# A change to a kernel

A Trainium2 kernel in raw Bass. Each change is traced through the code before it is run; then its result is given, and at the end why.

## The inputs

From the reference program:

~~~python
kernel_name = 'mk_conv_seq_d2_conv_nchw128_54ff0b'
~~~

The reference program's inputs, by name, type and shape:

~~~text
x: float32 [8, 128, 64, 64]
L0_conv_qkv_w: float32 [384, 128]
L0_conv_proj_w: float32 [128, 128]
L0_conv_attn_gn_g: float32 [128]
L0_conv_attn_gn_b: float32 [128]
L0_conv_he_dw_w: float32 [384, 1, 3, 3]
L0_conv_he_gn1_g: float32 [384]
L0_conv_he_gn1_b: float32 [384]
L0_conv_he_pw_w: float32 [384, 384]
L0_conv_he_gn2_g: float32 [384]
L0_conv_he_gn2_b: float32 [384]
L0_conv_alpha: float32 [1]
L0_conv_ffn_w1: float32 [256, 128]
L0_conv_ffn_gn1_g: float32 [256]
L0_conv_ffn_gn1_b: float32 [256]
L0_conv_ffn_w2: float32 [128, 256]
L0_conv_ffn_gn2_g: float32 [128]
L0_conv_ffn_gn2_b: float32 [128]
L1_conv_Wq: float32 [16, 128]
L1_conv_bq: float32 [16]
L1_conv_Wk: float32 [16, 128]
L1_conv_bk: float32 [16]
L1_conv_Wv: float32 [128, 128]
L1_conv_bv: float32 [128]
L1_conv_Wo: float32 [128, 128]
L1_conv_bo: float32 [128]
L1_conv_gamma: float32 [1]
~~~

## The kernel

This version passes the check below. Parts that the changes do not touch are left out, as marked.

~~~python
import concourse.bass as bass
from concourse import mybir
from contextlib import ExitStack
import numpy as np
from collections import namedtuple
B, C, H, W = 8, 128, 64, 64
N1 = H * W
HH = H // 2
N0 = HH * HH
NH, HD = 8, 16
KEEP = N0 // 2
NT = N0 // 128
PAIRS = NH // 2
R = 16
MT1 = N1 // 128
NCH = N1 // 512
TERMS = [(0, 0), (0, 1), (1, 0), (1, 1), (0, 2), (2, 0)]
KS = 16 * len(TERMS)
KA = KS + 3
# ... lines 20 to 25 stand in the diff
ON_ACT = [split() for h in range(NH)]
ON_DVE = [[[[i for i in range(4 * g, 4 * g + 4) if i not in c[g]] for g in range(2)] for c in ON_ACT[h]] for h in range(NH)]
def running(tables):
    n, upto = 0, {}
    for h in range(NH):
        for k in range(COUNTS):
            for g in range(2):
                n += len(tables[h][k][g])
                upto[h, k, g] = n
    return upto, n
ACT_UPTO, ACT_ALL = running(ON_ACT)
DVE_UPTO, DVE_ALL = running(ON_DVE)
V_AG, V_AB, V_H1G, V_H1B, V_H2G, V_H2B, V_F1G, V_F1B, V_F2G, V_F2B = 0, 1, 2, 5, 8, 11, 14, 16, 18, 19
V_BQK, V_BV, V_BO, V_ALPHA, V_GAMMA, NVEC = 20, 21, 22, 23, 24, 25
# ... lines 40 to 43 left out
GN_IND = [0, 1, 1, 4, 0]
Norm = namedtuple("Norm", "fin per at sem bank bn mv st gg gv sc sh sm")
class Chain:
# ... lines 47 to 55 left out
    def step(self):
        self.n += 1
        self.eng.sem_inc(self.sem, 1)
    def link(self, ins):
        self.did(ins)
        self.wait()
# ... lines 62 to 64 left out
def dwt_attention_kernel(nc, x, qkvT, projT, dw, pwT, w1T, w2T, qk1T, wv, woT, vec, cst, cstT, out,
                         images=B, taps=None):
    fp32, bf16, u32 = mybir.dt.float32, mybir.dt.bfloat16, mybir.dt.uint32
    ALU, ACT, AX = mybir.AluOpType, mybir.ActivationFunctionType, mybir.AxisListType
    ctx = ExitStack()
    with ctx:
# ... lines 71 to 74 left out
        scr0 = nc.dram_tensor("scr0", [2, NH, len(TERMS), HD, N0], bf16, kind="Internal").ap()
        scr1 = nc.dram_tensor("scr1", [3, 128, N0], bf16, kind="Internal").ap()
        scrL = nc.dram_tensor("scrL", [3, 128, N0], fp32, kind="Internal").ap()
        scrX = nc.dram_tensor("scrX", [B, 128, N1], fp32, kind="Internal").ap()
        scrO = nc.dram_tensor("scrO", [NH, HD, N0], fp32, kind="Internal").ap()
        scrD = nc.dram_tensor("scrD", [NH, N0], fp32, kind="Internal").ap()
# ... lines 81 to 86 left out
        w_qk1 = sb("w_qk1", [128, 32])
        w_vo = sb("w_vo", [128, 128])
        vecs = sb("vecs", [128, NVEC])
# ... lines 90 to 97 left out
        mhalf = sb("mhalf", [128, 128])
        arena = sb("arena", [128, 2 * NT, N0])
        work = sb("work", [128, 14, N0])
# ... lines 101 to 104 left out
        ON = sb("ON", [128, 4, 128])
# ... lines 106 to 108 left out
        VT = sb("VT", [128, NT, NH, HD + 1])
# ... lines 110 to 130 left out
        MK = sb("MK", [128, 2, NT], u32)
# ... lines 132 to 135 left out
        SSM = sb("SSM", [128, 128])
        RN = sb("RN", [128, 128])
# ... lines 138 to 156 left out
        def units(a, n):
            return flat[:, a * N0:(a + n) * N0]
        def places(a, n):
            return shelf[:, a * N0:(a + n) * N0]
        JA, JD = work[:, 12:14, :], work[:, 2:4, :]
# ... lines 162 to 165 left out
        JDu = JD.bitcast(u32)
        Xin, DW = places(0, 4), work[:, 4:6, :]
        SQ, RE = places(0, 2), places(0, 2).rearrange("p (k c) -> p k c", c=128)
        DN, Y = work[:, 0:3, :], work[:, 3:6, :]
        PT = places(6, 3).bitcast(bf16).rearrange("p (a n) -> p a n", a=3)
        LL, QK = places(9, 1), places(10, 2)
        w_v, w_oT = arena[:, 0, 0:128], arena[:, 0, 128:256]
        XQ, DL, GA = units(0, 4), arena[:, 4:7, :], units(7, 1)
        DL0, X1 = units(4, 1), units(12, 4)
        OC, OB = units(5, 1), units(6, 1)
        HF = units(4, 8).rearrange("p (o n) -> p o n", o=2)
        F2 = HF[:, 1, :]
        Q1 = units(8, 1)
        PT1 = units(9, 2).bitcast(bf16)[:, 0:3 * N0].rearrange("p (a n) -> p a n", a=3)
        PS = ctx.enter_context(nc.psum_tensor("PS", [128, 8, 512], fp32))
        def bank2(k):
            return PS[:, 2 * k:2 * k + 2, :].rearrange("p a n -> p (a n)")
        def sumcell(l1):
            return PS[0:1, 0, 0:1] if l1 else PS[0:1, 4, 0:1]
        def turncell(l1):
            return PS[0:24, 1, 0:128] if l1 else PS[0:24, 4, 128:256]
        def maxbank(c, k, both):
            if not both:
                return 4 if k % 2 == 0 else 7
            return 6 if c == 0 and k % 2 else 4
        def pairbanks(k, both):
            return 2 if both or k % 2 == 0 else 0
        def scores(h, i):
            return arena[:, (h % 2) * NT + i, :]
        def qp(h):
# ... lines 196 to 202 stand in the diff
        s = {n: sem("s_" + n) for n in names}
        block = ctx.enter_context(nc.Block())
        @block.sync
        def _(sp):
            def load_x(b, part):
                sp.dma_start(Xin[:, 2 * N0 * part:2 * N0 * part + 2 * N0],
                             x[bass.ds(b, 1), :, 2 * N0 * part:2 * N0 * part + 2 * N0].rearrange("a c n -> c (a n)")).then_inc(s["xin"], 16)
            def load_parts(b):
                sp.wait_ge(s["pv"], b * (NH * NT) + (NH - 1) * NT)
                for o in range(3):
                    sp.dma_start(DL[:, o, :], scrL[o]).then_inc(s["dld"], 16)
                sp.dma_start(XQ, x[bass.ds(b, 1)].rearrange("a c n -> c (a n)")).then_inc(s["xl"], 16)
            def load_head(h):
                done = s["hq%d" % (h % 3)]
                for w in range(2):
                    sp.dma_start(QK0[0:KS, h % 3, w, :], scr0[w, h].rearrange("j d n -> (j d) n")).then_inc(done, 16)
            def store_planes(n, t, made):
                sp.wait_ge(s[made], (n + 1) * 2)
                for j, pair in enumerate(TERMS):
                    for w in range(2):
                        if pair[w] == t:
                            sp.dma_start(scr0[w, :, j, :, :], PT[:, t, w * N0:w * N0 + N0]).then_inc(s["scrw"], 16)
            def load_done(b, first):
# ... lines 226 to 236 left out
                sp.dma_start(OB[rows],
                             scrD[heads].unsqueeze(1).to_broadcast([NH - 1 if first else 1, HD, N0])).then_inc(s["ol"], 16)
# ... lines 239 to 270 left out
            def slots(b, l0, l1, more=True):
# ... lines 272 to 285 left out
                for h in range(-1, NH + 1):
                    if l0 and h == NH - 1:
                        load_parts(b)
                        if more:
                            sp.wait_ge(s["dls"], (b + 1) * 48)
                            sp.sem_inc(s["free"], 1)
                            load_x(b + 1, 0)
                    if head(h):
                        sp.wait_ge(s["tpt"], b * NH + h + 1)
                        for p in range(3):
                            sp.dma_start(QK0[KS + p:KS + p + 1, h % 3, 0:1, :].rearrange("p h (i n) -> p (h i) n", n=128),
                                         TPT[8 * p:8 * p + 8, h % 2, :]).then_inc(s["qt"], 16)
# ... lines 298 to 310 left out
                    if l0 and h == NH - 1:
                        sp.wait_ge(s["xg"], (b + 1) * 4)
                        sp.sem_inc(s["free"], 1)
# ... lines 314 to 316 left out
            def between(f, n, fin, opn):
                if fin:
                    load_done(f, False)
                if opn:
                    store_planes(n, 0, "p0")
                    store_planes(n, 1, "p1")
                    store_planes(n, 2, "p2")
                    sp.wait_ge(s["vt"], (n + 1) * 2)
                    sp.sem_inc(s["free"], 1)
                    sp.wait_ge(s["scrw"], (n + 1) * 192)
                    for h in range(3):
                        load_head(h)
                if fin:
# ... lines 330 to 338 left out
                    sp.dma_start(scrX[bass.ds(f, 1)].rearrange("a c n -> c (a n)"), X1).then_inc(s["xs"], 16)
# ... lines 340 to 343 left out
            for dst, src in ((w_qkv, qkvT), (w_proj, projT), (w_dw, dw), (w_pw, pwT), (w_1, w1T), (w_2, w2T),
                             (w_qk1, qk1T), (w_v, wv), (w_oT, woT), (vecs, vec), (cons, cst), (indT, cstT)):
# ... lines 346 to 363 left out
        def _(pe):
            mm = nc.tensor.matmul
            def slots(b, l0, l1):
# ... lines 367 to 371 left out
                def score(h, i):
                    if not head(h):
                        return
                    if i >= 1 or h >= 1 and not l1:
                        pe.wait_ge(s["eva"], (b * NH + h) * NT + i)
                    elif h == 0:
                        pe.wait_ge(s["vt"], (b + 1) * 2)
                        pe.wait_ge(s["qn"], (b + 1) * 4)
                        pe.wait_ge(s["kon"], b + 1)
                        need(pe, s["q1c"], b)
                    elif h == 1:
                        pe.wait_ge(s["eva"], (b * NH + h) * NT)
# ... lines 384 to 387 left out
                    for c in range(2):
                        last = mm(PS[:, c, :], qp(h)[0:KS, 128 * i:128 * i + 128], kp(h)[0:KS, 512 * c:512 * c + 512],
                                  start=True, stop=True)
                    last.then_inc(s["S"], 1)
                def found_sum(h):
# ... lines 393 to 395 left out
                    if l1 and h + 1 < NH:
                        pe.wait_ge(s["eva"], (b * NH + h + 2) * NT)
                    elif l1:
                        pe.wait_ge(s["p"], (b * NH + h) * NT)
                    mm(sumcell(l1), FOUND[:, h % 2, :], mhalf[:, 0:1], start=True, stop=True).then_inc(s["fsum"], 1)
                def turn(h):
                    if not head(h):
                        return
                    pe.wait_ge(s["tp"], b * NH + h + 1)
                    mm(turncell(l1), TP[:, h % 2].rearrange("p a i -> p (a i)"), identb[:, :],
                       start=True, stop=True).then_inc(s["tt"], 1)
                def score_t(h, mt):
# ... lines 408 to 411 left out
                    else:
                        pe.wait_ge(s["qt"], (b * NH + h + 1) * 48)
                    for c in range(2):
                        last = mm(PS[:, c if l1 else 2 + c, :], kp(h)[0:KA, 128 * mt:128 * mt + 128], qp(h)[0:KA, 512 * c:512 * c + 512],
                                  start=True, stop=True)
                    last.then_inc(s["st"], 1)
                def weigh(h, mt):
# ... lines 419 to 423 left out
                    for q in range(4):
                        last = mm(PS[32 * q:32 * q + HD + 1, 7, 0:256], VT[:, mt, h, :],
                                  scores(h, mt)[:, 256 * q:256 * q + 256], start=(mt == 0), stop=(mt == NT - 1),
                                  tile_position=(0, 32 * q))
                    last.then_inc(s["pv"], 1)
                def maxima(c, k):
# ... lines 430 to 447 left out
                    mm(PS[:, maxbank(c, k, l0), :], QP1[0:KS, c * 512 + 128 * i:c * 512 + 128 * i + 128], KP1[0:KS, 512 * w:512 * w + 512],
                       start=True, stop=True).then_inc(s["m"], 1)
                def maxrow(c):
# ... lines 451 to 453 left out
                    mm(PS[0:12, 4, 0:128], MP[:, :, :].rearrange("p a i -> p (a i)"), identb[:, :],
                       start=True, stop=True).then_inc(s["mt"], 1)
                def l1_score(j, k):
# ... lines 457 to 461 left out
                    for t in range(2):
                        mt = 2 * k + t
                        last = mm(PS[:, pairbanks(k, l0) + t, :], KP1[0:KA, 128 * mt:128 * mt + 128], QP1[0:KA, j * 512:j * 512 + 512],
                                  start=True, stop=True)
                    last.then_inc(s["st1"], 1)
                def l1_weigh(j, k, halves=(0, 1)):
# ... lines 468 to 475 left out
                    for t in halves:
                        mt = 2 * k + t
                        for i in range(4):
                            last = mm(PS[:, 5 + i // 2, 136 * (i % 2):136 * (i % 2) + 129],
                                      P1[:, (16 * j + k) % 3, t, 128 * i:128 * i + 128], V1[:, mt, :],
                                      start=(mt == 0 and i % 2 == 0), stop=(mt == MT1 - 1), skip_group_check=True)
                    if halves[-1] == 1:
                        last.then_inc(s["pv1"], 1)
                def l1_turn(j):
# ... lines 485 to 488 left out
                    for i in range(4):
                        last = mm(PS[:, 4, 128 * i:128 * i + 128], ON[:, i, :], ident, start=True, stop=True)
                    last.then_inc(s["nt"], 1)
# ... lines 492 to 662 left out
            def between(f, n, fin, opn):
                def proj(h):
# ... lines 665 to 667 left out
                    mm(PS[:, h, :], w_proj[:, :], OC[:, 512 * h:512 * h + 512], start=True, stop=True).then_inc(s["pj"], 1)
                def group(g):
                    N = NORM[g]
# ... lines 671 to 678 left out
                    for k in range(GN_BLK[g]):
                        last = mm(PS[0:32, N.bank, 0:2], inds[:, GN_IND[g] + k, :], N.st[:, k, :], start=(k == 0),
                                  stop=(k == GN_BLK[g] - 1))
                    last.then_inc(s[N.sem + "2"], 1)
                def ungroup(g):
                    N = NORM[g]
# ... lines 685 to 688 left out
                    for k in range(GN_BLK[g]):
                        last = mm(PS[:, N.bank, 8 + 2 * k:10 + 2 * k], indT[:, GN_IND[g] + k, :], N.gg[:, :], start=True, stop=True)
                    last.then_inc(s[N.sem + "5"], 1)
                def ffn1(k):
# ... lines 693 to 699 left out
                    mm(PS[:, k % 4, :], w_1[:, 128 * o:128 * o + 128], X1[:, 512 * ch:512 * ch + 512],
                       start=True, stop=True).then_inc(s["f1"], 1)
                def ffn2(ch):
                    if not fin:
                        return
                    pe.wait_ge(s["ge"], f * 8 + 2 * (ch // 2) + 2)
                    if ch >= 4:
                        pe.wait_ge(s["f2c"], f * 8 + ch - 3)
                    for o in range(2):
                        last = mm(PS[:, ch % 4, :], w_2[:, o, :], HF[:, o, 512 * ch:512 * ch + 512], start=(o == 0), stop=(o == 1))
                    last.then_inc(s["f2"], 1)
                def qk1():
                    if not fin:
                        return
# ... lines 714 to 727 stand in the diff
                        last = mm(PS[:, 2 + k % 2, 128 * m:128 * m + 128], X1[:, 128 * mt:128 * mt + 128], w_vo[:, :],
                                  start=True, stop=True)
                    last.then_inc(s["v1p"], 1)
                def qk0(i):
                    if not opn:
                        return
                    g, h = divmod(i, 2)
                    if i == 0:
                        pe.wait_ge(s["ll"], n + 1)
                        need(pe, s["qn"], n * 4)
                        if fin:
                            pe.wait_ge(s["y1"], f * NCH + 2)
                    else:
                        pe.wait_ge(s["sq"], n * 4 + i)
                    if i == 1:
                        pe.wait_ge(s["vt"], n * 2 + 1)
                    mm(PS[:, 4, :], w_qkv[:, 128 * g:128 * g + 128], LL[:, 512 * h:512 * h + 512], start=True, stop=True)\
                        .then_inc(s["qk"], 1)
                def squares():
                    if not opn:
                        return
                    pe.wait_ge(s["sq"], n * 4 + 4)
                    for nt in range(NT):
                        for g in range(2):
                            k = nt * 2 + g
                            last = mm(PS[:, 4, 8 * k:8 * k + 8], SQ[:, g * N0 + nt * 128:g * N0 + nt * 128 + 128], headind,
                                      start=True, stop=True)
                    last.then_inc(s["ss"], 1)
                def values0(h):
                    if not opn:
                        return
                    pe.wait_ge(s["ll"], n + 1)
                    if h == 0:
                        pe.wait_ge(s["sq"], n * 4 + 1)
                    else:
                        pe.wait_ge(s["ssm"], n + 1)
                    for m in range(4):
                        mt = 4 * h + m
                        last = mm(PS[:, 4, m * 128:m * 128 + 128], LL[:, mt * 128:mt * 128 + 128], w_qkv[:, 256:384],
                                  start=True, stop=True)
                    last.then_inc(s["v"], 1)
                def spread(i):
# ... lines 770 to 772 left out
                    if i == 0:
                        pe.wait_ge(s["re"], n + 1)
                        pe.wait_ge(s["vt"], n * 2 + 2)
                    else:
                        pe.wait_ge(s["qn"], n * 4 + i)
                    for m in range(4):
                        nt = 4 * h + m
                        last = mm(PS[:, 4, m * 128:m * 128 + 128], RE[:, nt * 2 + g, :], ident, start=True, stop=True)
                    last.then_inc(s["rb"], 1)
                def conv(k, h, row):
                    if not opn:
                        return
                    if row == 0:
                        pe.wait_ge(s["pad"], n * 3 + k + 1)
                        if k >= 1:
                            pe.wait_ge(s["ye"], n * (2 * NPE) + 2 * (k - 1) + h + 1)
                    for t in range(3):
                        last = mm(PS[:, 5 + h, :].rearrange("p (y x) -> p y x", x=HH), diag[:, 9 * k + 3 * row + t, :],
                                  PAD[:, k, 16 * h + row:16 * h + row + 16, t:t + HH],
                                  start=(row == 0 and t == 0), stop=(row == 2 and t == 2))
                    if row == 2:
                        last.then_inc(s["cv"], 1)
                def points(o, h):
# ... lines 796 to 802 left out
                    for k in range(3):
                        last = mm(PS[:, 5 + h, :], w_pw[:, k, 128 * o:128 * o + 128], Y[:, k, 512 * h:512 * h + 512],
                                  start=(k == 0), stop=(k == 2))
                    last.then_inc(s["pw"], 1)
# ... lines 807 to 845 left out
                ffn2(2)
                ffn2(3)
                ffn2(4)
                group(1)
                ffn2(5)
                ungroup(1)
                spread(2)
                ffn2(6)
                spread(3)
                ffn2(7)
                points(0, 0)
                group(4)
                points(0, 1)
                ungroup(4)
# ... lines 860 to 868 stand in the diff
                ungroup(2)
                values1(3)
                values1(4)
                values1(5)
                values1(6)
                values1(7)
            pe.wait_ge(s["w"], 16 * 12)
            mm(PS[:, 0, 0:128], w_v[:, :], w_oT[:, :], start=True, stop=True)
            mm(PS[:, 1, 0:1], w_oT[:, :], vecs[:, V_BV:V_BV + 1], start=True, stop=True).then_inc(s["wvo"], 1)
            pe.wait_ge(s["dset"], DSET)
            pe.wait_ge(s["dgl"], NPE)
            between(0, 0, False, True)
            slots(0, True, False)
            with pe.Fori(1, images - 1) as b:
# ... lines 883 to 889 left out
        def _(act):
            A = nc.scalar.activation
            def slots(b, l0, l1):
# ... lines 893 to 897 left out
                def evict(h, i):
# ... lines 899 to 905 left out
                    act.wait_ge(s["S"], (b * NH + h) * NT + i + 1)
                    A(scores(h, i), bank2(0), ACT.Copy, scale=0.25, accum_out=SUM[:, h % 2, i:i + 1]).then_inc(s["eva"], 1)
                def count(h, k, i):
# ... lines 909 to 913 left out
                    if m >= 2:
                        act.wait_ge(s["ca"], b * ACT_ALL + m - 1)
                    A(JKA[:, m % 2, :], scores(h, i), ACT.Sign, scale=-1.0, bias=T[:, h % 2, i:i + 1],
                      accum_out=CA[:, h % 2, i:i + 1]).then_inc(s["ca"], 1)
                def turned(h):
                    if not head(h):
                        return
                    act.wait_ge(s["tt"], b * NH + h + 1)
                    A(TPT[:, h % 2, :], turncell(l1), ACT.Copy).then_inc(s["tpt"], 1)
                def expo(h, mt):
                    if not head(h):
                        return
                    G = (b * NH + h) * NT + mt
# ... lines 927 to 929 left out
                    A(JA[:, mt % 2, :], bank2(0 if l1 else 1), ACT.Exp, scale=0.25).then_inc(s["e"], 1)
                def l1_exp(j, k):
# ... lines 932 to 936 left out
                    A(P1[:, (16 * j + k) % 3, :, :].rearrange("p t n -> p (t n)"), PS[:, u:u + 2, :].rearrange("p a n -> p (a n)"),
                      ACT.Exp, scale=0.25).then_inc(s["e1"], 1)
                def maxrow(c):
# ... lines 940 to 943 left out
                    A(MPT[:, :], PS[0:12, 4, 0:128], ACT.Copy).then_inc(s["mpt"], 1)
# ... lines 945 to 1067 left out
            def between(f, n, fin, opn):
                def band0():
# ... lines 1070 to 1072 left out
                    A(DL0, PS[:, 0:2, :].rearrange("p a n -> p (a n)"), ACT.Identity, scale=SC[:, 0:1], bias=SH[:, 0:1])\
                        .then_inc(s["dll"], 1)
                def ffn1(k):
# ... lines 1076 to 1079 left out
                    A(HF[:, o, 512 * ch:512 * ch + 512], PS[:, k % 4, :], ACT.Copy).then_inc(s["hc"], 1)
                def gelu(i):
# ... lines 1082 to 1085 left out
                    v = HF[:, o, N0 * q:N0 * q + N0]
                    A(v, v, ACT.Gelu, scale=SC[:, o:o + 1], bias=SH[:, o:o + 1]).then_inc(s["ge"], 1)
                def ffn2(ch):
                    if not fin:
                        return
                    act.wait_ge(s["f2"], f * 8 + ch + 1)
                    A(F2[:, 512 * ch:512 * ch + 512], PS[:, ch % 4, :], ACT.Copy).then_inc(s["f2c"], 1)
                def norm2(q):
                    if not fin:
                        return
                    act.wait_ge(s["gs"], f * 3 + 3)
                    v = F2[:, N0 * q:N0 * q + N0]
                    A(v, v, ACT.Identity, scale=SC[:, 0:1], bias=SH[:, 0:1]).then_inc(s["f2n"], 1)
                def qk1():
# ... lines 1100 to 1106 stand in the diff
                    if t == 0:
                        act.wait_ge(s["q1c"], f + 1)
                        A(PT1[:, 0, :], Q1, ACT.Copy).then_inc(s["p10"], 1)
                    else:
                        act.wait_ge(s["r11"], f + 1)
                        A(PT1[:, 1, :], Q1, ACT.Copy).then_inc(s["p11"], 1)
                def values1(k):
                    if not fin:
                        return
                    act.wait_ge(s["v1p"], f * 8 + k + 1)
                    A(V1[:, 4 * k:4 * k + 4, 0:128], PS[:, 2 + k % 2, :].rearrange("p (m c) -> p m c", c=128), ACT.Copy)\
                        .then_inc(s["v1c"], 1)
                def qk0(i):
                    if not opn:
# ... lines 1121 to 1123 left out
                    act.wait_ge(s["qk"], n * 4 + i + 1)
                    A(QK[:, 512 * i:512 * i + 512], PS[:, 4, :], ACT.Copy).then_inc(s["qkc"], 1)
                def square(i):
                    if not opn:
                        return
                    if i == 0:
                        act.wait_ge(s["pad"], (n + 1) * 3)
                    act.wait_ge(s["qk"], n * 4 + i + 1)
                    act.wait_ge(s["qkc"], n * 4 + i + 1)
                    A(SQ[:, 512 * i:512 * i + 512], PS[:, 4, :], ACT.Square).then_inc(s["sq"], 1)
                def values0(h):
# ... lines 1135 to 1137 left out
                    A(VT[:, 4 * h:4 * h + 4, :, 0:HD], PS[:, 4, :].rearrange("p (m h d) -> p m h d", h=NH, d=HD), ACT.Copy)\
                        .then_inc(s["vt"], 1)
                def part0(t, g):
# ... lines 1141 to 1144 left out
                    else:
                        act.wait_ge(s["r1"], n * 2 + g + 1)
                    A(PT[:, t, N0 * g:N0 * g + N0], QK[:, N0 * g:N0 * g + N0], ACT.Copy).then_inc(s["p%d" % t], 1)
                def conv(k, h):
                    if not opn:
                        return
                    if k == 0 and h == 0:
                        act.wait_ge(s["pad"], (n + 1) * 3)
                    act.wait_ge(s["cv"], n * (2 * NPE) + 2 * k + h + 1)
                    act.wait_ge(s["bc"], n * 6 + 2 * k + h + 1)
                    A(Y[:, k, 512 * h:512 * h + 512], PS[:, 5 + h, :], ACT.Copy).then_inc(s["ye"], 1)
                def silu(k):
# ... lines 1157 to 1163 left out
                    A(Y[:, k, :], Y[:, k, :], ACT.Silu, scale=SCH[:, k:k + 1], bias=SHH[:, k:k + 1]).then_inc(s["si"], 1)
                def points(o, h):
# ... lines 1166 to 1171 left out
                    A(DN[:, o, 512 * h:512 * h + 512], PS[:, 5 + h, :], ACT.Copy).then_inc(s["de"], 1)
                def band(o):
# ... lines 1174 to 1177 left out
                    A(DN[:, o, :], DN[:, o, :], ACT.Identity, scale=SCH[:, o:o + 1], bias=SHH[:, o:o + 1]).then_inc(s["dn"], 1)
# ... lines 1179 to 1222 left out
                silu(0)
                silu(1)
                silu(2)
                ffn2(6)
                ffn2(7)
                part0(0, 1)
                points(0, 0)
                part0(1, 0)
                points(0, 1)
                part0(1, 1)
                norm2(0)
                norm2(1)
                points(1, 0)
# ... lines 1236 to 1245 stand in the diff
                part1(1)
                values1(3)
                band(0)
                values1(4)
                values1(5)
                band(1)
                values1(6)
                band(2)
                values1(7)
            act.wait_ge(s["wvo"], 1)
            A(w_vo[:, :], PS[:, 0, 0:128], ACT.Copy).then_inc(s["ws"], 1)
            act.wait_ge(s["dset"], DSET)
            between(0, 0, False, True)
# ... lines 1259 to 1267 left out
        def _(dve):
            V = nc.vector
            def slots(b, l0, l1):
# ... lines 1271 to 1278 left out
                def counted(h, k, g):
                    if ON_ACT[h][k][g]:
                        dve.wait_ge(s["ca"], b * ACT_ALL + ACT_UPTO[h, k, g])
                    if ON_DVE[h][k][g]:
                        dve.wait_ge(s["cd"], b * DVE_ALL + DVE_UPTO[h, k, g])
                def centre(h, g):
                    if not head(h):
                        return
                    dve.wait_ge(s["eva"], (b * NH + h) * NT + 4 * g + 4)
                    V.tensor_scalar(T[:, h % 2, cols(g)], SUM[:, h % 2, cols(g)], 1.0 / N0, None, ALU.mult).then_inc(s["t"], 1)
                def update(h, k, g):
# ... lines 1290 to 1293 left out
                    if ON_ACT[h][k][g]:
                        V.scalar_tensor_tensor(t, CA[:, h % 2, cols(g)], -0.5 / GAIN[k], t, ALU.mult, ALU.add).then_inc(s["t"], 1)
                    else:
                        cp.link(V.scalar_tensor_tensor(t, CD[:, h % 2, cols(g)], 1.0 / GAIN[k], t, ALU.mult, ALU.add))
                        V.tensor_scalar(t, t, -KEEP / GAIN[k], None, ALU.add).then_inc(s["t"], 1)
                def count(h, k, i):
# ... lines 1300 to 1304 left out
                    if m >= 2:
                        dve.wait_ge(s["cd"], b * DVE_ALL + m - 1)
                    V.tensor_scalar(JKD[:, m % 2, :], scores(h, i), T[:, h % 2, i:i + 1], None, ALU.is_ge, ALU.add,
                                    accum_out=CD[:, h % 2, i:i + 1]).then_inc(s["cd"], 1)
                def excess(h, g):
# ... lines 1310 to 1313 left out
                    cp.link(V.tensor_scalar(e, CA[:, h % 2, cols(g)], -0.5, 0.25, ALU.mult, ALU.add))
                    cp.did(V.tensor_scalar(FL[:, h % 2, cols(g)].bitcast(u32), e.bitcast(u32), 0x80000000, 0x3FFFFFFF,
# ... lines 1316 to 1328 left out
                def flip(h, i):
# ... lines 1330 to 1333 left out
                    cp.did(V.tensor_scalar(JDu[:, c, :], JDu[:, c, :], FL[:, h % 2, i:i + 1].bitcast(u32), None, ALU.bitwise_xor))
# ... lines 1335 to 1342 left out
                def match(h):
# ... lines 1344 to 1346 left out
                    m8u = M8[:, c].rearrange("p i j -> p i j").bitcast(u32)
                    cp.wait()
                    cp.did(V.tensor_scalar(AE[:, c, :].bitcast(u32), EC[:, c, :].bitcast(u32), 0x7FFFFFFF, None, ALU.bitwise_and))
                    cp.link(V.tensor_tensor(m8u, m8u, FL[:, c, :].bitcast(u32).unsqueeze(2).to_broadcast([128, NT, 8]), ALU.bitwise_xor))
                    cp.did(V.tensor_tensor(OH[:, c], AE[:, c, :].unsqueeze(2).to_broadcast([128, NT, 8]),
                                           window.unsqueeze(1).to_broadcast([128, NT, 8]), ALU.subtract))
                    cp.link(V.tensor_tensor(PM[:, c, :, 1:8], M8[:, c, :, 0:7], M8[:, c, :, 1:8], ALU.add))
                    cp.link(V.tensor_tensor(OH[:, c], OH[:, c], OH[:, c], ALU.mult))
                    cp.link(V.tensor_scalar(OH[:, c], OH[:, c], 0.25, None, ALU.is_lt))
                    V.tensor_reduce(FOUND[:, c, :], OH[:, c], AX.XY, ALU.add).then_inc(s["fnd"], 1)
                def middle(h):
# ... lines 1358 to 1360 left out
                    cp.link(V.tensor_tensor(PM[:, c, :, 1:8], PM[:, c, :, 1:8], OH[:, c, :, 1:8], ALU.mult))
                    cp.link(V.tensor_reduce(TS[:, c, :], PM[:, c, :, 1:8], AX.X, ALU.add))
                    cp.did(V.scalar_tensor_tensor(TF[:, c, :], TS[:, c, :], 0.5, T[:, c, :], ALU.mult, ALU.add))
                def bisect(h):
# ... lines 1365 to 1367 left out
                    with dve.Fori(0, BISECT):
                        V.tensor_tensor(TN[:, :], LO[:, :], HI[:, :], ALU.add)
                        dve.drain()
                        V.tensor_scalar(TN[:, :], TN[:, :], 0.5, None, ALU.mult)
                        dve.drain()
                        for i in range(NT):
                            V.tensor_scalar(JD[:, i % 2, :], scores(h, i), TN[:, i:i + 1], None, ALU.is_ge, ALU.add,
# ... lines 1375 to 1388 left out
                    V.tensor_tensor(TN[:, :], LO[:, :], TN[:, :], ALU.add)
                    dve.drain()
                    V.tensor_scalar(TF[:, h % 2, :], TN[:, :], 0.5, None, ALU.mult)
                    dve.drain()
                def threshold(h):
# ... lines 1394 to 1397 left out
                    cp.link(V.tensor_scalar(FOUNDI[:, :], sumcell(l1), -2.0, None, ALU.mult))
                    found = dve.value_load(FOUNDI[0:1, 0:1], min_val=0, max_val=N0)
                    with dve.If(found < N0):
                        bisect(h)
                    cp.link(V.tensor_scalar(TP[:, c, 0, :], TF[:, c, :], -4.0, None, ALU.mult))
                    cp.link(V.scalar_tensor_tensor(TR[:, c, :], TF[:, c, :], -4.0, TP[:, c, 0, :], ALU.mult, ALU.subtract))
                    cp.link(V.tensor_copy(TP[:, c, 1, :], TR[:, c, :]))
                    V.tensor_tensor(TP[:, c, 2, :], TR[:, c, :], TP[:, c, 1, :], ALU.subtract).then_inc(s["tp"], 1)
                def mask(h, mt):
# ... lines 1407 to 1409 left out
                    V.scalar_tensor_tensor(scores(h, mt), bank2(0 if l1 else 1), 0.0, JA[:, mt % 2, :], ALU.is_ge, ALU.mult)\
# ... lines 1411 to 1414 left out
                def mix(h, t):
# ... lines 1416 to 1421 left out
                    elif t == "s":
                        cp.wait(made["a"])
                        cp.did(V.tensor_tensor(D[0], D[0], D[2], ALU.add))
# ... lines 1425 to 1427 left out
                    elif t == 2:
                        cp.wait(made[0])
                        cp.did(V.scalar_tensor_tensor(GA, GA, -1.0, D[1], ALU.mult, ALU.subtract))
# ... lines 1431 to 1433 left out
                    else:
                        cp.wait(made[1])
                        cp.did(V.tensor_tensor(D[0], D[0], D[1], ALU.add))
                    made[t] = cp.n
                def base(h, k):
# ... lines 1439 to 1444 left out
                    cp.did(V.scalar_tensor_tensor(v, v, 1.2, g.rearrange("p (y x) -> p y x", x=HH), ALU.mult, ALU.add))
                    made["b%d" % k] = cp.n
                def based(h):
# ... lines 1448 to 1450 left out
                    dve.sem_inc(s["xg"], 4)
# ... lines 1452 to 1474 left out
                def parts(c):
# ... lines 1476 to 1479 left out
                    cp.link(V.tensor_reduce(MM[:, :], MX[:, c % 2], AX.X, ALU.max))
                    cp.link(V.tensor_scalar(MP[:, 0, :], MM[:, :], -1.0, None, ALU.mult))
                    cp.link(V.scalar_tensor_tensor(MR[:, :], MM[:, :], -1.0, MP[:, 0, :], ALU.mult, ALU.subtract))
                    cp.link(V.tensor_copy(MP[:, 1, :], MR[:, :]))
                    V.tensor_tensor(MP[:, 2, :], MR[:, :], MP[:, 1, :], ALU.subtract).then_inc(s["mp"], 1)
                def l1_norm(j):
# ... lines 1486 to 1490 left out
                    cp.link(V.reciprocal(RD[:, :].rearrange("p (k i) -> p k i", i=2), o[:, :, :, 128]))
                    cp.link(V.tensor_scalar(RD[:, :], RD[:, :], vecs[:, V_GAMMA:V_GAMMA + 1], None, ALU.mult))
                    for k in range(2):
                        last = V.tensor_tensor(ON[:, 2 * k:2 * k + 2, :], o[:, k, :, 0:128],
                                               RD[:, 2 * k:2 * k + 2].unsqueeze(2).to_broadcast([128, 2, 128]), ALU.mult)
                    last.then_inc(s["on"], 1)
                def l1_out(j):
# ... lines 1498 to 1502 left out
                    V.scalar_tensor_tensor(YO[:, j % 2, :], PS[:, 4, :], gbo[:, 0:1], XR[:, j % 2, :],
                                           ALU.add, ALU.add).then_inc(s["y1"], 1)
# ... lines 1505 to 1720 left out
            def between(f, n, fin, opn):
# ... lines 1722 to 1726 left out
                def heads_out():
# ... lines 1728 to 1730 left out
                    V.tensor_tensor(OC, OC, OB, ALU.mult).then_inc(s["oc"], 1)
# ... lines 1732 to 1737 left out
                def moments(g):
                    N = NORM[g]
# ... lines 1740 to 1747 left out
                    ch.link(V.tensor_tensor(N.st[:, 0:nb, 1], N.mv[:, 0:nb, 0], N.mv[:, 0:nb, 0], ALU.mult))
                    ch.link(V.tensor_tensor(N.st[:, 0:nb, 1], N.st[:, 0:nb, 1], N.mv[:, 0:nb, 1], ALU.add))
                    V.tensor_copy(N.st[:, 0:nb, 0], N.mv[:, 0:nb, 0]).then_inc(s[N.sem + "1"], 1)
                def variance(g):
                    N = NORM[g]
# ... lines 1753 to 1756 left out
                    ch.link(V.tensor_scalar(N.gg[:, :], PS[0:32, N.bank, 0:2], 1.0 / GN_CH[g], None, ALU.mult))
                    ch.link(V.tensor_tensor(N.gv[:, 0:1], N.gg[:, 0:1], N.gg[:, 0:1], ALU.mult))
                    ch.link(V.tensor_tensor(N.gv[:, 0:1], N.gg[:, 1:2], N.gv[:, 0:1], ALU.subtract))
                    V.tensor_scalar(N.gv[:, 0:1], N.gv[:, 0:1], 0.0, 1e-6, ALU.max, ALU.add).then_inc(s[N.sem + "3"], 1)
                def scales(g):
                    N = NORM[g]
# ... lines 1763 to 1768 left out
                    ch.link(V.tensor_tensor(N.sc[:, 0:nb], bc[:, :, 1], vecs[:, GN_G[g]:GN_G[g] + nb], ALU.mult))
                    ch.link(V.tensor_tensor(N.sm[:, 0:nb], bc[:, :, 0], N.sc[:, 0:nb], ALU.mult))
                    V.tensor_tensor(N.sh[:, 0:nb], vecs[:, GN_B[g]:GN_B[g] + nb], N.sm[:, 0:nb], ALU.subtract)\
                        .then_inc(s["gs" if N.fin else "hs"], 1)
                def add0(k):
# ... lines 1774 to 1777 left out
                    V.tensor_tensor(pixels(X1, k), pixels(XQ, k), DL0.rearrange("p (y x) -> p y x", x=HH), ALU.add).then_inc(s["x1"], 1)
# ... lines 1779 to 1791 left out
                def add2(q):
                    if not fin:
                        return
                    dve.wait_ge(s["f2n"], f * 4 + q + 1)
                    v = X1[:, N0 * q:N0 * q + N0]
                    V.tensor_tensor(v, v, F2[:, N0 * q:N0 * q + N0], ALU.add).then_inc(s["x2"], 1)
                def part1(t):
                    if not fin:
                        return
                    if t == 1:
                        dve.wait_ge(s["p10"], f + 1)
                        V.tensor_tensor(Q1, Q1, PT1[:, 0, :], ALU.subtract).then_inc(s["r11"], 1)
                    else:
                        dve.wait_ge(s["p11"], f + 1)
                        V.tensor_tensor(PT1[:, 2, :], Q1, PT1[:, 1, :], ALU.subtract).then_inc(s["p12"], 1)
                def clamp():
                    if not opn:
# ... lines 1809 to 1814 stand in the diff
                    dve.wait_ge(s["rb"], n * 4 + i + 1)
                    dve.wait_ge(s["qkc"], n * 4 + i + 1)
                    v = QK[:, 512 * i:512 * i + 512]
                    V.tensor_tensor(v, v, PS[:, 4, :], ALU.mult).then_inc(s["qn"], 1)
                def part0(t, g):
                    if not opn:
                        return
                    v = QK[:, N0 * g:N0 * g + N0]
                    if t == 1:
                        dve.wait_ge(s["p0"], n * 2 + g + 1)
                        V.tensor_tensor(v, v, PT[:, 0, N0 * g:N0 * g + N0], ALU.subtract).then_inc(s["r1"], 1)
                    else:
                        dve.wait_ge(s["p1"], n * 2 + g + 1)
                        V.tensor_tensor(PT[:, 2, N0 * g:N0 * g + N0], v, PT[:, 1, N0 * g:N0 * g + N0], ALU.subtract)\
                            .then_inc(s["p2"], 1)
                def taps(k, t):
# ... lines 1831 to 1835 left out
                    if t == 0:
                        dve.wait_ge(s["pad"], (n + 1) * 3)
                        ch.did(V.tensor_scalar(o, v, w, None, ALU.mult))
                    else:
                        ch.wait(tap[k])
                        ch.did(V.scalar_tensor_tensor(o, v, w, o, ALU.mult, ALU.add))
                    tap[k] = ch.n
                    if t == 8:
                        ch.wait()
                        dve.sem_inc(s["dc%d" % k], 1)
                def conv(k, h):
# ... lines 1847 to 1853 left out
                    if k == 2 and h == 1:
                        dve.wait_ge(s["bc"], (n + 1) * 6)
                        ch.step()
                        mark["bh"] = ch.n
                def points(o, h):
# ... lines 1859 to 1862 left out
                    if o == 2 and h == 1:
                        dve.wait_ge(s["bw"], (n + 1) * 6)
                        ch.step()
                        mark["bh"] = ch.n
                taps(2, 0)
                taps(2, 1)
                taps(1, 0)
                taps(2, 2)
                heads_out()
                taps(1, 1)
                proj(0)
                proj(1)
                moments(0)
                variance(0)
                taps(2, 3)
                scales(0)
                taps(1, 2)
                add0(0)
# ... lines 1881 to 1886 stand in the diff
                ffn1(0)
                ffn1(1)
                taps(1, 4)
                ffn1(2)
                ffn1(3)
                ffn1(4)
                taps(1, 5)
                ffn1(5)
                ffn1(6)
                conv(0, 0)
                ffn1(7)
                ffn1(8)
                ffn1(9)
                ffn1(10)
# ... lines 1901 to 1963 left out
            ch.did(V.memset(mhalf[:, :], -0.5))
            ch.did(V.memset(V1[:, :, 128:129], 1.0))
            for name, n in (("pv1", 3), ("e1", 1), ("mr", 1), ("on", 1), ("mt", 1), ("mpt", 1), ("mq", 48), ("nt", 1), ("y1", 2),
                            ("out0", 16), ("out1", 16)):
                dve.sem_inc(s[name], n)
            dve.wait_ge(s["w"], 16 * 12)
            ch.did(V.tensor_copy(identb[:, :], ident))
            ch.did(V.tensor_scalar(w_dw[:, :], w_dw[:, :], 0.5, None, ALU.mult))
            ch.did(V.tensor_scalar(w_qkv[:, :], w_qkv[:, :], 0.5, None, ALU.mult))
            for c, n in ((V_AG, 2), (V_F2G, 2), (V_H2G, 6)):
                ch.did(V.tensor_scalar(vecs[:, c:c + n], vecs[:, c:c + n], 0.1, None, ALU.mult))
            ch.wait()
            ch.did(V.tensor_scalar(vecs[:, V_H2G:V_H2G + 6], vecs[:, V_H2G:V_H2G + 6], vecs[:, V_ALPHA:V_ALPHA + 1], None, ALU.mult))
            dve.wait_ge(s["ws"], 1)
            ch.link(V.tensor_tensor(gbo[:, :], PS[:, 1, 0:1], vecs[:, V_BO:V_BO + 1], ALU.add))
            ch.link(V.tensor_tensor(gbo[:, :], gbo[:, :], vecs[:, V_GAMMA:V_GAMMA + 1], ALU.mult))
# ... lines 1980 to 1990 left out
        def _(pool):
            G = nc.gpsimd
            TT = G.tensor_tensor
            def power(f, n, fin, opn, g):
                N = NORM[g]
# ... lines 1996 to 1998 left out
                TT(N.gg[:, 1:2], N.gv[:, 0:1], mhalf[0:32, 0:1], ALU.pow).then_inc(s[N.sem + "4"], 1)
            def between(f, n, fin, opn):
                pool.sem_clear(s["pimg"])
# ... lines 2002 to 2005 left out
                def pairs(k):
# ... lines 2007 to 2009 left out
                    if k == 0:
                        pool.wait_ge(s["xin"], (n + 1) * 32)
                        if fin:
                            pool.wait_ge(s["ca"], (f + 1) * ACT_ALL)
                            pool.wait_ge(s["cd"], (f + 1) * DVE_ALL)
                        TT(square(DW[:, 0, :]), x1, x2, ALU.add).then_inc(s["pimg"], 1)
                    elif k == 1:
                        pool.wait_ge(s["pimg"], 1)
                        TT(x1, x2, x1, ALU.subtract).then_inc(s["pimg"], 1)
                    elif k == 2:
                        TT(square(DW[:, 1, :]), x3, x4, ALU.add).then_inc(s["pimg"], 1)
                    else:
                        pool.wait_ge(s["pimg"], 3)
                        TT(x3, x4, x3, ALU.subtract).then_inc(s["pimg"], 1)
                def bands(k):
# ... lines 2025 to 2027 left out
                    if k == 0:
                        pool.wait_ge(s["pimg"], 4)
                        if fin:
                            pool.wait_ge(s["st"], (f * NH + NH - 1) * NT)
                        TT(LL, DW[:, 0, :], DW[:, 1, :], ALU.add).then_inc(s["ll"], 1)
                        return
                    o = PAD[:, k - 1, 1:HH + 1, 1:HH + 1]
                    if k == 1:
                        need(pool, s["cv"], n * (2 * NPE))
                        need(pool, s["bc"], n * 6)
                        last = TT(o, square(DW[:, 1, :]), square(DW[:, 0, :]), ALU.subtract)
                    elif k == 2:
                        last = TT(o, d2, d3, ALU.add)
# ... lines 2041 to 2055 stand in the diff
                    if not opn:
                        return
                    pool.wait_ge(s["p2"], (n + 1) * 2)
                    pool.wait_ge(s["vt"], (n + 1) * 2)
                    pool.sem_inc(s["pimg"], 1)
                    G.memset(QK0[KS:KA, :, 1, :], 1.0).then_inc(s["kon"], 1)
                pairs(0)
                pairs(1)
                pairs(2)
                pairs(3)
                bands(0)
                bands(1)
# ... lines 2068 to 2074 stand in the diff
                power(f, n, fin, opn, 4)
                key_ones()
                power(f, n, fin, opn, 2)
            pool.wait_ge(s["dset"], DSET)
            for k in range(NPE):
                TT(diag[:, 9 * k:9 * k + 9, :], ident.unsqueeze(1).to_broadcast([128, 9, 128]),
                   w_dw[:, 9 * k:9 * k + 9].unsqueeze(2).to_broadcast([128, 9, 128]), ALU.mult).then_inc(s["dgl"], 1)
            between(0, 0, False, True)
            with pool.Fori(1, images - 1) as b:
                between(b - 1, b, True, True)
            between(images - 2, images - 1, True, True)
            between(images - 1, images, True, False)
DSET = 15
OUTS = (NH - 1) * 128 + 64
# ... lines 2089 to 2128 left out
~~~

## The check

Each version is built for the chip and then run in the instruction-level simulator with its race detector on. The run must end, and the outputs must be finite and agree with the reference within bounds. A version can fail by a data race, a semaphore race, a deadlock, NaN or inf, wrong values, a read of memory that it has not written, or a refusal by the build. The simulator fills memory that was never written with NaN and refuses most reads of bytes that still belong to an earlier tile.

## Change 1, to the kernel above

~~~diff
--- before.py
+++ after.py
@@ -20,6 +20,7 @@
 COUNTS = 4
 BISECT = 32
 NPE = 1
+ROOT = 0.338444 * 2.0 ** -64
 GAIN = [6266.0, 9500.0, 14000.0]
 def split():
     return [[[0, 1, 2, 3], [4, 5, 6, 7]], [[0, 1, 2, 3], [4, 5, 6, 7]], [[0, 1, 2, 3], []], [[0, 1, 2, 3], [4, 5, 6, 7]]]
@@ -196,7 +197,7 @@
             return QK0[:, h % 3, 0, :]
         def kp(h):
             return QK0[:, h % 3, 1, :]
-        names = """w ws wvo xin ll pad qk sq qkc ss ssm re rb p0 r1 p1 p2 scrw hq0 hq1 hq2 v vt S eva t ca cd tp tt tpt qt
+        names = """rn w ws wvo xin ll pad qk sq qkc ss ssm re rb p0 r1 p1 p2 scrw hq0 hq1 hq2 v vt S eva t ca cd tp tt tpt qt
           st e p pv o od rd odr ol oc pj fnd fsum dll cv pw x1 dgl f1 hc ge f2 f2c f2n x2 xs q1 q1c p10 r11 p11 p12
           scrw1 qp1 v1p v1c m mr mp mt mpt mq st1 e1 pv1 on nt xr0 xr1 y1 out0 out1 dset dimg dpr pimg g1 g2 g3 g4
           g5 gs u1 u2 u3 u4 u5 hs qn ye si de dn bc bw xg xl dld dls kon dc1 dc2 free""".split()
@@ -714,14 +715,16 @@
                     pe.wait_ge(s["x2"], (f + 1) * 4)
                     for j in range(4):
                         for h in range(2):
-                            last = mm(PS[32 * j:32 * j + 32, h, :], w_qk1[:, :], X1[:, j * N0 + 512 * h:j * N0 + 512 * h + 512],
+                            last = mm(PS[32 * j:32 * j + 32, 2 + h, :], w_qk1[:, :], X1[:, j * N0 + 512 * h:j * N0 + 512 * h + 512],
                                       start=True, stop=True, tile_position=(0, 32 * j))
                     last.then_inc(s["q1"], 1)
                 def values1(k):
                     if not fin:
                         return
                     pe.wait_ge(s["x2"], f * 4 + k // 2 + 1)
-                    if k >= 2:
+                    if k < 2:
+                        pe.wait_ge(s["q1c"], f + 1)
+                    else:
                         pe.wait_ge(s["v1c"], f * 8 + k - 1)
                     for m in range(4):
                         mt = 4 * k + m
@@ -860,9 +863,9 @@
                 points(1, 0)
                 points(1, 1)
                 points(2, 0)
-                values1(0)
                 points(2, 1)
                 qk1()
+                values1(0)
                 group(2)
                 values1(1)
                 values1(2)
@@ -1100,7 +1103,7 @@
                     if not fin:
                         return
                     act.wait_ge(s["q1"], f + 1)
-                    A(Q1, PS[:, 0:2, :].rearrange("p a n -> p (a n)"), ACT.Identity, bias=vecs[:, V_BQK:V_BQK + 1]).then_inc(s["q1c"], 1)
+                    A(Q1, PS[:, 2:4, :].rearrange("p a n -> p (a n)"), ACT.Identity, bias=vecs[:, V_BQK:V_BQK + 1]).then_inc(s["q1c"], 1)
                 def part1(t):
                     if not fin:
                         return
@@ -1236,10 +1239,10 @@
                 norm2(2)
                 norm2(3)
                 points(1, 1)
-                values1(0)
                 points(2, 0)
                 points(2, 1)
                 qk1()
+                values1(0)
                 part1(0)
                 values1(1)
                 values1(2)
@@ -1809,6 +1812,18 @@
                         return
                     dve.wait_ge(s["ss"], n + 1)
                     V.tensor_scalar(SSM[:, :], PS[:, 4, 0:128], 1e-24, None, ALU.max).then_inc(s["ssm"], 1)
+                def norms():
+                    if not opn:
+                        return
+                    dve.wait_ge(s["ssm"], n + 1)
+                    y, t = RN[:, :], JA[:, 1, 0:128]
+                    ch.link(V.tensor_scalar(y.bitcast(u32), SSM[:, :].bitcast(u32), 1, 0x7FFFFFFF, ALU.logical_shift_right, ALU.bitwise_xor))
+                    ch.link(V.tensor_scalar(y, y, ROOT, None, ALU.mult))
+                    for step in range(3):
+                        ch.link(V.tensor_tensor(t, y, y, ALU.mult))
+                        ch.link(V.scalar_tensor_tensor(t, t, -0.5, SSM[:, :], ALU.mult, ALU.mult))
+                        ch.link(V.scalar_tensor_tensor(y, t, 1.5, y, ALU.add, ALU.mult))
+                    dve.sem_inc(s["rn"], 1)
                 def normal(i):
                     if not opn:
                         return
@@ -1881,6 +1896,7 @@
                 add0(1)
                 add0(2)
                 clamp()
+                norms()
                 add0(3)
                 taps(1, 3)
                 taps(2, 4)
@@ -2041,15 +2057,11 @@
                     else:
                         last = TT(o, d3, d2, ALU.subtract)
                     last.then_inc(s["pad"], 1)
-                def norms():
-                    if not opn:
-                        return
-                    pool.wait_ge(s["ssm"], n + 1)
-                    TT(RN[:, :], SSM[:, :], mhalf[:, :], ALU.pow).then_inc(s["pimg"], 1)
                 def repeat():
                     if not opn:
                         return
-                    pool.wait_ge(s["pimg"], 5)
+                    pool.wait_ge(s["rn"], n + 1)
+                    pool.sem_inc(s["pimg"], 1)
                     G.tensor_copy(RE.rearrange("p k (h d) -> p (k h) d", d=HD),
                                   RN[:, :].unsqueeze(2).to_broadcast([128, 128, HD])).then_inc(s["re"], 1)
                 def key_ones():
@@ -2068,7 +2080,6 @@
                 bands(2)
                 bands(3)
                 power(f, n, fin, opn, 0)
-                norms()
                 repeat()
                 power(f, n, fin, opn, 3)
                 power(f, n, fin, opn, 1)
~~~

### Trace

1. Hunks in order.
 - A constant `ROOT` is added.
 - A semaphore `rn` is added.
 - PE `qk1` moves from banks 0, 1 to 2, 3.
 - PE `values1(k)` waits `q1c` for k < 2.
 - In the PE list `values1(0)` moves behind `points(2, 1)` and `qk1`.
 - ACT `qk1` reads `PS[:, 2:4, :]`.
 - The ACT list moves `values1(0)` the same way.
 - DVE gains `norms()`, which writes `RN` and the scratch `JA[:, 1, 0:128]`, and calls it after `clamp()`.
 - Pool loses `norms()`. `repeat` waits `rn` instead of `pimg` 5 and adds 1 to `pimg` itself.

2. Seed arithmetic. `logical_shift_right` by 1, then XOR with 0x7FFFFFFF, gives 0x7FFFFFFF − (s>>1), because the shifted word is below 2^31.
 - For s = 1.0 the word is 0x3F800000, shifted 0x1FC00000, XORed 0x603FFFFF, which is about 1.5·2^65. Times 0.338444·2^-64 this is 1.015 against 1.
 - For s = 2 it is 0x5FFFFFFF, about 2^65, giving 0.677 against 0.707, or −4.3 %.
 - For s = 3 it is 0x5FDFFFFF, 1.75·2^64, giving 0.592 against 0.577.
 - For s = 4 it gives 0.508 against 0.5.

 The seed is within about 4.3 % over a binade pair.

3. Newton steps. `t = y*y`, `t = (t*-0.5)*SSM`, `y = (t+1.5)*y` is the standard inverse square root step, with error about 1.5e². From 0.043 the errors run 2.8e-3, 1.2e-5, 2e-10, so three steps end at fp32 rounding. Could a range overflow? `clamp` gives s ≥ 1e-24, so the raw seed is near 2^105, the scaled y near 1e12, and y² near 1e24, all finite. `ROOT`, about 1.8e-20, is a normal fp32. The removed `pow` with `mhalf` = −0.5 computed the same quantity, so values agree to rounding.

4. Operand legality. The first instruction is all u32 with bit-vector operations in both slots. The Trainium skill, on DVE scalar operands and raw-bit mode, states that immediates there are raw 32-bit patterns and logical shifts are exact. The unchanged `V.tensor_scalar(AE..., 0x7FFFFFFF, None, ALU.bitwise_and)` uses that immediate. A logical shift itself appears in no other printed line, so a builder objection stays a small unknown. The other operands are fp32 SBUF on 128 partitions from partition 0, so the two inputs start in one quadrant.

5. Ordering inside `norms`. It waits `s["ssm"], n + 1`, which `clamp` raises on completion, so `SSM` is visible. Each of the eleven instructions is in `ch.link`, which counts and then waits, so each read of `y` or `t` follows its writer's completion. Then `dve.sem_inc(s["rn"], 1)` comes after the last wait. An increment from the sequencer alone is no completion signal, but here the drained chain stands in front of it.

6. Does the longer chain upset other users of `ch`? `tap[k] = ch.n` and `mark["bh"] = ch.n` are taken at build time, so they shift with it. The chain's reset lies in lines left out.

7. Scratch `JA[:, 1, 0:128]`, unit 13 of `work`. Named neighbours: `Xin` is places 0–3, `DW` 4–5, `Y` 3–5, `PT` 6–8, `LL` 9, `QK` 10–11, with `shelf` apparently the flattened `work`. None reaches 12 or 13. Earlier users are ACT `expo` and DVE `mask`; mask consumes the last exponent on this same DVE queue. Where `JKA` and the `taps` output lie is not printed. If `JKA` shared this unit, DVE `counted` waits every `ca` of a head before going on.

8. Does a later ACT write meet unfinished `norms`? The next slots' `count` reads `T`, which DVE produces by `centre` behind `norms` in its queue, and `norms` has already waited for its last link. `expo` needs the thresholds, later still. The exact waits are omitted, but this data flow orders them.

9. `RN` and `RE`. Pool waits `rn >= n + 1`, so `RN` is written. `RE` overlays `SQ`, which PE `squares` reads; `ss` rises after those, `clamp` waits `ss`, and `rn` comes later. Rewriting `RN` next image: DVE `normal` waits `rb`, PE `spread` waits `re`, and that follows Pool's read. So the old contents are consumed.

10. `pimg` counts. Four TT instructions give 1..4; `bands(0)` waits 4. Formerly `norms` gave 5 and `repeat` waited for it. Now `pool.sem_inc(s["pimg"], 1)` gives 5 and `key_ones` 6, so the total is unchanged and the printed waits are 1, 3 and 4. The wait of 4 has passed before the manual increment, so no engine increment can substitute for another. `sem_clear` comes at the next between on the same queue. `rn` starts at 0, gains 1 per opened image and is never cleared: targets are 1, 2, …, images. The last call, with `opn` False, returns on both sides.

11. A cycle through Pool? Pool runs `power(…, 0)`, then `repeat`. DVE runs `variance(0)`, `scales(0)`, `add0(0..2)`, `clamp`, `norms`. The power needed by `scales(0)` precedes `repeat`; `norms` needs nothing from Pool past it. The order is acyclic.

12. Banks 2 and 3 before `qk1`. `ffn2(6)` uses bank 2 and `ffn2(7)` bank 3. ACT copies them out to `F2` under `f2c`. `qk1` waits `x2 >= (f+1)*4`; `add2` waits `f2n`, `norm2` waits the third `gs`, which needs statistics of all `F2`. Both banks are therefore evacuated. The eight matmuls take distinct quadrant and bank pairs, each with `start=True`, so no open accumulation is broken.

13. After `qk1`. ACT waits `q1 >= f+1`, reads banks 2, 3, raises `q1c`. PE `values1(0)` (bank 2) and `values1(1)` (bank 3) both wait `q1c >= f+1`. `values1(2)` waits `v1c >= 8f+1`, `values1(7)` waits `8f+6`, the copy of k = 5 in the same bank 3. Every rewrite follows its reader.

14. `group(2)` can run while ACT reads bank 2; `N.bank` is in omitted lines. In the old list it already ran between `values1(0)` and `values1(1)`. That suggests another bank but does not print it.

15. Deadlock from the moves? PE order is now `points(2,0)`, `points(2,1)`, `qk1`, `values1(0)`, `group(2)`; ACT has `points(2,0)`, `points(2,1)`, `qk1`, `values1(0)`, `part1(0)`. These match. `qk1` stood behind `points(2,1)` on PE before, with the same `x2` demand, and `values1(0)` adds only `q1c`, which ACT raises ahead of its own `values1(0)`. `part1` waits `q1c`, then `r11`; `part1(0)`, which waits `q1c` alone, does not depend on later PE work.

16. Next slots: banks 0, 1 are now released earlier, and `need(pe, s["q1c"], b)` stays satisfied. Banks 2, 3 end with the same `values1(6)` and `values1(7)` as before.

17. Weighing: no printed line leads to a fault. The riskiest new access is the `JA[:, 1, 0:128]` scratch, closed by the disjoint unit numbers and by `ch.link` before `rn`; next is the bank 2, 3 reuse, closed by `pe.wait_ge(s["q1c"], f + 1)`. The residue is omitted overlays and the builder's view of the shift. The forecast is a pass.

Verdict before the run: it passes the check (chance of passing: 85 in 100).

### Result

The version passed the check. It also gave the right result on a Trainium2 chip.

## Why change 1 passed

A near version deadlocked:

~~~text
DeadlockException: Deadlock detected!
simulate(): machine quiescent with 24 timeline(s) still parked — deadlock:
  Core 0: PE waits for ACT, ACT waits for PE.
  The program has branches, so an instruction said to be still to come may never run.
  Core 0: PE is stuck at I-2162 (Matmult, kernel.py:731): s_q1c (Sem160) is 0 and must be >= 1. ACT I-13081 (Activation, kernel.py:1106) would add 1, but comes 7 instructions after I-13069, where ACT is stuck; 2 more instructions would add to it.
  Core 0: ACT is stuck at I-13069 (Activation, kernel.py:1120): s_v1p (Sem167) is 0 and must be >= 1. PE I-2165 (Matmult, kernel.py:731) would add 1, b
~~~

From that version to this one:

~~~diff
--- before.py
+++ after.py
@@ -864,7 +864,7 @@
                 points(1, 1)
                 points(2, 0)
-                values1(0)
                 points(2, 1)
                 qk1()
+                values1(0)
                 group(2)
                 values1(1)
@@ -1240,8 +1240,8 @@
                 norm2(3)
                 points(1, 1)
-                values1(0)
                 points(2, 0)
                 points(2, 1)
                 qk1()
+                values1(0)
                 part1(0)
                 values1(1)
~~~

The easiest place to break was the order of `values1(0)` and `qk1` on PE and ACT. The change moves the `qk1` result into banks 2 and 3, which `values1(0)` and `values1(1)` overwrite, so PE now waits `pe.wait_ge(s["q1c"], f + 1)` for k < 2. Only ACT's `qk1` raises `q1c`, once it has read `PS[:, 2:4, :]`.

The rule comes from the code: a wait must not stand ahead, in its own in-order list, of what its producer needs. ACT's `values1(0)` waits `s["v1p"]`, which PE's `values1(0)` raises, and ACT's `qk1` waits `s["q1"]`, which PE's `qk1` raises. Both lists must therefore run `qk1` first, as this version does.

The near version kept `values1(0)` ahead of `qk1` in both lists. Its message names that pair: PE stuck at I-2162 with `s_q1c` at 0, needing 1; ACT stuck at I-13069 with `s_v1p` at 0, and I-13081, which would raise `s_q1c`, 7 instructions later. Each engine waited for something behind the other's wait.

Before the change `values1(0)` did not wait `q1c`, so the old order was safe. Here PE issues `qk1`, ACT copies and raises `q1c`, and only then does `values1(0)` proceed; the passing run and the right chip result agree.

The trace in hindsight. Step 15 decided it: it compared both lists and saw that `values1(0)` "adds only `q1c`, which ACT raises ahead of its own `values1(0)`", the order whose absence deadlocked the near version. Step 13 closed the bank reuse. Steps 6, 7, 8 and 14 rest partly on left-out lines or a guess, as does step 12's remark on statistics of all `F2`. The pass settles the builder's view of the operands for this build, and the runs showed no fault from the overlays or from `group(2)`.

To carry over. When a change adds a wait so that one engine may reuse a PSUM bank, check in both engines' instruction lists that the producer of that semaphore stands ahead of anything that needs the waiting instruction's result.
